# A change to a kernel

A Trainium2 kernel in raw Bass. Each change is traced through the code before it is run; then its result is given, and at the end why.

## The inputs

From the reference program:

~~~python
kernel_name = 'mk_seq_preln_d1_jaxref_r8_1b1e2f'
_drawn_inputs = setup_inputs
def setup_inputs(seed: int=0):
    np.random.seed(seed)
    _w = jnp.asarray
    def _L0_attn_setup():
        import jax, jax.numpy as jnp
        import numpy as np
        B, T, D = (2, 256, 128)
        H = 16
        HD = D // H
        key = jax.random.key(seed)
        ks = jax.random.split(key, 6)
        s = D ** (-0.5)
        x = jax.random.normal(ks[0], (B, T, D), dtype=jnp.float32)
        Wq = jax.random.normal(ks[1], (D, D), dtype=jnp.float32) * s
        Wk = jax.random.normal(ks[2], (D, D), dtype=jnp.float32) * s
        Wv = jax.random.normal(ks[3], (D, D), dtype=jnp.float32) * s
        Wo = jax.random.normal(ks[4], (D, D), dtype=jnp.float32) * s
        bo = jnp.zeros((D,), dtype=jnp.float32)
        return {'x': x, 'Wq': Wq, 'Wk': Wk, 'Wv': Wv, 'Wo': Wo, 'bo': bo}
    _L0_attn_in = _L0_attn_setup()
    def _L0_ffn_setup():
        import jax, jax.numpy as jnp
        import numpy as np
        TEMPERATURE = 1.0
        TOPK = 2
        key = jax.random.key(seed)
        ks = jax.random.split(key, 6)
        S, B, H, F, E = (256, 4, 128, 512, 8)
        x = jax.random.normal(ks[0], (S, B, H), dtype=jnp.float32)
        gate_w = jax.random.normal(ks[1], (E, H), dtype=jnp.float32) * (1.0 / np.sqrt(H))
        w1 = jax.random.normal(ks[2], (E, H, F), dtype=jnp.float32) * (1.0 / np.sqrt(H))
        b1 = jnp.zeros((E, F), dtype=jnp.float32)
        w2 = jax.random.normal(ks[3], (E, F, H), dtype=jnp.float32) * (1.0 / np.sqrt(F))
        b2 = jnp.zeros((E, H), dtype=jnp.float32)
        return {'x': x, 'gate_w': gate_w, 'w1': w1, 'b1': b1, 'w2': w2, 'b2': b2}
    _L0_ffn_in = _L0_ffn_setup()
    _d = {'L0_attn_x': _L0_attn_in['x'], 'L0_attn_Wq': _L0_attn_in['Wq'], 'L0_attn_Wk': _L0_attn_in['Wk'], 'L0_attn_Wv': _L0_attn_in['Wv'], 'L0_attn_Wo': _L0_attn_in['Wo'], 'L0_attn_bo': _L0_attn_in['bo'], 'L0_ffn_gate_w': _L0_ffn_in['gate_w'], 'L0_ffn_w1': _L0_ffn_in['w1'], 'L0_ffn_b1': _L0_ffn_in['b1'], 'L0_ffn_w2': _L0_ffn_in['w2'], 'L0_ffn_b2': _L0_ffn_in['b2']}
    _x0 = _d['L0_attn_x']
    _d['L0_attn_x'] = jax.random.normal(jax.random.fold_in(jax.random.key(seed), 1), (8, 512, 128), dtype=_x0.dtype)
    del _x0
    return _d
def setup_inputs(seed=0):
    import zlib
    import numpy as np
    out = dict(_drawn_inputs(seed))
    spreads = {'L0_attn_bo': (0.0, 0.1), 'L0_ffn_b1': (0.0, 0.274), 'L0_ffn_b2': (0.0, 0.1)}
    factors = {}
    for name, (base, spread) in spreads.items():
        noise = np.random.default_rng([zlib.crc32(name.encode()), seed]).standard_normal(out[name].shape)
        drawn = base * np.exp(spread * noise) if base else spread * noise
        out[name] = jnp.asarray(drawn.astype(out[name].dtype))
    for name, factor in factors.items():
        out[name] = (out[name] * factor).astype(out[name].dtype)
    return out
~~~

## The kernel

This version passes the check below. Parts that the changes do not touch are left out, as marked.

~~~python
from contextlib import ExitStack
import concourse.bass as bass
from concourse import mybir
F32 = mybir.dt.float32
BF16 = mybir.dt.bfloat16
U32 = mybir.dt.uint32
I32 = mybir.dt.int32
ALU = mybir.AluOpType
ACT = mybir.ActivationFunctionType
AX_X = mybir.AxisListType.X
P = 128
BATCH, T, D = 8, 512, 128
HEADS = 16
HD = D // HEADS
CH = T // P
TILES = BATCH * CH
GROUPS = 4
GH = HEADS // GROUPS
STEPS = BATCH * GROUPS
# ... lines 20 to 29 left out
E, F, TOPK = 8, 512, 2
FC = F // P
HALVES = 2
HTILES = TILES // HALVES
# ... lines 34 to 39 stand in the diff
DIGITS = ROUND + 3
SLOTS_UP = ROUNDS * ROUND + DIGITS
STATIC0 = BATCH // 2 + 1
STATS = (STATIC0, 0)
# ... lines 44 to 53 stand in the diff
    + [[(2, h, 0), (0, h, 3 * P)] for h in range(GH)]
    + [[(1, h, 0), (1, h + 1, 2 * P)] for h in range(0, GH, 2)]
# ... lines 56 to 60 left out
PT_COLS = GH * 10 * P
def at_least(eng, sem, n):
    if not isinstance(n, int) or n > 0:
        eng.wait_ge(sem, n)
def there(i):
    return not isinstance(i, int) or i < SLOTS
def at(b, g, step):
    return isinstance(b, int) and divmod(b * GROUPS + g, GROUPS) == step
# ... lines 69 to 81 left out
def layer(nc, x, wq, wk, wv, wo, bo, gate_w, w1, b1, w2, b2, out):
    with ExitStack() as ctx:
        def sb(name, shape, dt=F32):
            return ctx.enter_context(nc.sbuf_tensor(name, shape, dt))
        def ps(name, shape):
            return ctx.enter_context(nc.psum_tensor(name, shape, F32))
        def sem(name):
            return ctx.enter_context(nc.semaphore(name))
        def sems(name, n):
            return [sem(f"{name}{i}") for i in range(n)]
        x_all = sb("x_all", [P, TILES, D])
        stats = sb("stats", [P, TILES, 6])
        mean = sb("mean", [P, TILES])
        rstd = sb("rstd", [P, TILES])
# ... lines 96 to 103 left out
        identf = sb("identf", [P, P])
# ... lines 105 to 107 left out
        xn = sb("xn", [P, 2, CH, D])
        xnT = sb("xnT", [P, 2, T])
        qrest = sb("qrest", [P, 2, T])
# ... lines 111 to 117 stand in the diff
        Qs = sb("Qs", [P, GROUPS, GH, T], BF16)
        Ks = sb("Ks", [P, GROUPS, GH, T], BF16)
        Vs = sb("Vs", [P, GROUPS, CH, GH, VW])
        PT = sb("PT", [P, PT_COLS])
# ... lines 122 to 125 left out
        Os = sb("Os", [P, 2, T])
# ... lines 127 to 129 left out
        w2_sb = sb("w2_sb", [P, E, FC, D])
        b2_b = sb("b2_b", [P, E * D])
        gate_rows = sb("gate_rows", [E, D])
# ... lines 133 to 139 stand in the diff
        cst = sb("cst", [P, E + HTILES + SLOTS_UP])
        back = cst[:, 0:E]
        starts = cst[:, E:E + HTILES]
# ... lines 143 to 146 left out
        rmax, rz = sb("rmax", [P, HTILES]), sb("rz", [P, HTILES])
        picks = sb("picks", [P, E, HTILES], BF16)
        tot, inc, pos, rank = (sb(n, [P, E, HTILES]) for n in ("tot", "inc", "pos", "rank"))
        need = sb("need", [P, E, HTILES])
# ... lines 151 to 171 stand in the diff
        psT = ps("psT", [P, 4, 512])
# ... lines 173 to 175 left out
        x_in, w_in, wo_in, gate_in = sems("x_in", BATCH), sem("w_in"), sem("wo_in"), sem("gate_in")
        wperm, consts, const_step = sem("wperm"), sem("consts"), sem("const_step")
        slots_set, rows_cleared = sem("slots_set"), sem("rows_cleared")
        ln = sem("ln")
        var_done, std_done = sem("var_done"), sem("std_done")
        xn_ready, xT_ready, xT_copied = sems("xn_ready", 2), sems("xT_ready", 2), sems("xT_copied", 2)
        qkv_ready, first_parts, rests, second_parts, v_copied = (
            sems(n, 2) for n in ("qkv_ready", "first_parts", "rests", "second_parts", "v_copied"))
        qsplit_done, ksplit_done = sems("qsplit_done", 2), sems("ksplit_done", 2)
        q_stored, k_stored = sems("q_stored", 2), sems("k_stored", 2)
        xb_done = sem("xb_done")
        qk_loaded, shift_loaded = sems("qk_loaded", GROUPS), sems("shift_loaded", GROUPS)
        v_loaded = sem("v_loaded")
        scores_ready, scores_used = sems("scores_ready", 2), sems("scores_used", 2)
        shift_step, shift_split = sem("shift_step"), sems("shift_split", 2)
        shiftT_ready, shiftT_copied = sem("shiftT_ready"), sem("shiftT_copied")
        prob_ready, prob_done, masked = sems("prob_ready", 2), sems("prob_done", 2), sem("masked")
        pv_done = sems("pv_done", CH)
# ... lines 194 to 200 stand in the diff
        xn2_ready, xn2T_ready, xn2T_copied, scoresT_ready, scoresT_copied, logits_ready, logits_kept = (
            sem(n) for n in ("xn2_ready", "xn2T_ready", "xn2T_copied", "scoresT_ready", "scoresT_copied",
                             "logits_ready", "logits_kept"))
# ... lines 204 to 212 stand in the diff
        CLEAR = 5
        CLEARS = HALVES * BATCH * 16
# ... lines 215 to 217 left out
        def turns_of(eng, body):
            repeat(eng, FULL, body)
            for k in range(FULL, ROUNDS):
                body(k)
        block = ctx.enter_context(nc.Block())
        @block.sync
        def _(sp):
            x_v = x.rearrange("b (c p) d -> b p c d", p=P)
            sp.dma_start(x_all[:, 0:CH, :], x_v[0]).then_inc(x_in[0], 16)
            for dst, src in ((wq_sb, wq), (wk_sb, wk), (wv_sb, wv)):
                sp.dma_start(dst[:, :], src).then_inc(w_in, 16)
            for b in range(1, BATCH):
                sp.dma_start(x_all[:, b * CH:(b + 1) * CH, :], x_v[b]).then_inc(x_in[b], 16)
# ... lines 231 to 243 left out
            def store_parts(pair, u):
                b = pair * 2 + u
                sp.wait_ge(qsplit_done[u], pair + 1)
# ... lines 247 to 249 left out
                sp.wait_ge(ksplit_done[u], pair + 1)
                sp.dma_start(k_dram[b].rearrange("i g r t -> (g r) i t"), kparts[:, u, :, :]).then_inc(k_stored[u], 16)
            store_parts(0, 0)
            store_parts(0, 1)
            sp.wait_ge(q_stored[0], Q_STORES)
            sp.wait_ge(k_stored[0], K_STORES)
            sp.wait_ge(slots_set, GROUPS)
            sp.wait_ge(rows_cleared, 2)
# ... lines 258 to 261 left out
            for u in range(2):
# ... lines 263 to 271 stand in the diff
                sp.wait_ge(shiftT_copied, s + 1)
                sp.dma_start(Qs[SHIFT0:SHIFT0 + SHIFTS, g, :, :],
                             shiftT[:, g % 2, :].unsqueeze(1).to_broadcast([SHIFTS, GH, T])).then_inc(shift_loaded[g], 16)
            def step(b, g, last):
# ... lines 276 to 278 left out
                if g == 0:
                    sp.dma_start(w1_sb[:, bass.ds(b, 1), :].rearrange("p a f -> p (a f)"), w1[b]).then_inc(moe_in, 16)
# ... lines 281 to 285 left out
                if not last:
                    sp.wait_ge(prob_ready[1], (s + 1) * (NPROB // 2))
                    load_qk(b + 1, g)
            load_shift(0, 0)
            with sp.Fori(0, BATCH - 1) as b:
                for g in range(GROUPS):
# ... lines 292 to 324 stand in the diff
            def own_wait():
                pool.sem_inc(pool_turn, 1)
            pool.memset(identf[:, :], 0.0).then_inc(const_step, 1)
# ... lines 328 to 331 left out
            for m in (identf, identb):
                pool.affine_select(out=m[:, :], in_=m[:, :], compare_op=ALU.not_equal, fill=1.0, base=0,
                                   pattern=[[-1, P]], channel_multiplier=1).then_inc(consts, 1)
            pool.affine_select(out=mask_qk[:, :], in_=mask_qk[:, :], compare_op=ALU.is_ge, fill=NEG, base=0,
                               pattern=[[-1, P]], channel_multiplier=1).then_inc(consts, 1)
            for i in range(PARTS):
                pool.affine_select(out=own[:, :], in_=own[:, :], compare_op=ALU.not_equal, fill=1.0,
                                   base=-(SHIFT0 + i * GH), pattern=[[-1, GH]], channel_multiplier=1)\
# ... lines 340 to 344 left out
            pool.memset(Vs[:, :, :, :, :], 0.0).then_inc(const_step, 1)
# ... lines 346 to 352 stand in the diff
            pool.memset(resets[:, :, 0:1], 0.0).then_inc(sort_consts, 1)
            pool.memset(onesb[:, :], 1.0).then_inc(sort_consts, 1)
            pool.memset(ones_e[:, :], 1.0).then_inc(sort_consts, 1)
# ... lines 356 to 361 stand in the diff
            def third_k(pair, u):
# ... lines 363 to 366 left out
            def body(pair):
                for u in range(2):
                    if is_batch(*near(pair, u, -1)):
                        third_k(*near(pair, u, -1))
                    pool.wait_ge(xn_ready[u], pair + 1)
                    xs = x_all[:, bass.ts(pair * 2 + u, CH), :]
                    pool.tensor_tensor(xs, xs, bo_b[:, :].unsqueeze(1).to_broadcast([P, CH, D]), ALU.add)\
                        .then_inc(xb_done, 1)
            over_pairs(pool, body)
            third_k(BATCH // 2 - 1, 1)
            def load_v(b, g):
                own_wait()
# ... lines 379 to 382 left out
            def mask(s, i):
                for slot in sorted({n % 2 for n, task in enumerate(PROB_TASKS) if task[0] == i}):
                    done = max(n // 2 for n, task in enumerate(PROB_TASKS) if task[0] == i and n % 2 == slot) + 1
                    pool.wait_ge(prob_done[slot], s * (NPROB // 2) + done)
                own_wait()
                cols = T - i * P
                square = PT[:, PT0[i]:PT0[i] + GH * cols].rearrange("p (h n) -> p h n", h=GH)[:, :, 0:P]
                pool.affine_select(out=square, in_=square, compare_op=ALU.is_ge, fill=0.0, base=0,
                                   pattern=[[0, GH], [1, P]], channel_multiplier=-1).then_inc(masked, 1)
            def split_shift(s, g):
# ... lines 393 to 395 left out
                own_wait()
# ... lines 397 to 401 left out
                own_wait()
                pool.tensor_copy(nparts[:, par, :, 1, :], nrest[:, par, :, :]).then_inc(shift_step, 1)
# ... lines 404 to 416 stand in the diff
            pool.wait_ge(const_step, 9)
# ... lines 418 to 426 left out
            with pool.Fori(1, BATCH - 1) as b:
                for g in range(GROUPS):
# ... lines 429 to 455 stand in the diff
            for g in range(GROUPS // 2):
                act.activation(Ks[96:128, g, :, :], own[96:128, :].unsqueeze(2).to_broadcast([32, GH, T]), ACT.Copy)\
                    .then_inc(slots_set, 1)
            def root(t0, t1, n):
                act.wait_ge(var_done, n)
                act.activation(rstd[:, t0:t1], lnt[:, 3, t0:t1], ACT.Sqrt).then_inc(std_done, 1)
            def copy_xn(pair, u):
                act.wait_ge(xT_ready[u], pair + 1)
                at_least(act, qkv_ready[u], pair)
                act.activation(xnT[:, u, :], psS[:, u, :], ACT.Copy).then_inc(xT_copied[u], 1)
# ... lines 466 to 471 left out
            def body(pair):
                for u in range(2):
                    if isinstance(pair, int) and (pair, u) == (0, 1):
                        root(2 * CH, TILES, 2)
                    if is_batch(*near(pair, u, 1)):
                        copy_xn(*near(pair, u, 1))
                    if is_batch(*near(pair, u, -1)):
                        round_rests(*near(pair, u, -1))
                    act.wait_ge(qkv_ready[u], pair + 1)
                    at_least(act, q_stored[u], pair * Q_STORES)
                    at_least(act, k_stored[u], pair * K_STORES)
                    act.activation(qparts[:, u, 0, :], psT[:, 2 * u, :], ACT.Copy, scale=SCALE)
                    act.activation(kparts[:, u, 0, :], psT[:, 2 * u + 1, :], ACT.Copy).then_inc(first_parts[u], 1)
                    act.activation(v_all[:, bass.ts(pair * 2 + u, CH), :].rearrange("p c d -> p (c d)"), ps_v[u][:, :], ACT.Copy)\
                        .then_inc(v_copied[u], 1)
# ... lines 487 to 492 left out
            def exps(s, n):
                i, h0, nh = PROB_TASKS[n]
                slot, cols = n % 2, T - i * P
# ... lines 496 to 530 left out
            def step(b, g, first, last):
# ... lines 532 to 536 left out
                if not (last and g == GROUPS - 1):
                    before = None if first and g == 0 else b - (1 if g == 0 else 0)
# ... lines 539 to 574 left out
            def moe(half):
                def copy_xs(k, u):
                    k = half * (EVEN, ODD)[u] + k
                    act.wait_ge(xs_turned[u], k + 1)
                    at_least(act, h_ready[u], k)
                    act.activation(xsT[:, u, :], psS[:, u, 0:P], ACT.Copy).then_inc(xsT_copied[u], 1)
                def relu(k, u, e):
                    k = half * (EVEN, ODD)[u] + k
                    act.wait_ge(h_ready[u], k + 1)
                    at_least(act, y_ready[u], k)
                    for c in range(FC // 2):
                        last = act.activation(hT[:, u, c * P:(c + 1) * P], psT[:, 2 * u, c * P:(c + 1) * P], ACT.Relu,
                                              bias=b1T[:, bass.ds(e * FC + c, 1)])
                    last.then_inc(relu_act[u], 1)
                for i in range(3):
                    copy_xs(i // 2, i % 2)
                relu(0, 0, experts(act, half, 0)[0])
                def body(k):
                    es = experts(act, half, k)
                    for n in range(ROUND):
                        i = k * ROUND + n
                        if there(i + 1):
                            relu(k * 2 + (n + 1) // 2, (n + 1) % 2, es[n + 1])
                        if there(i + 3):
                            copy_xs(k * 2 + (n + 3) // 2, (n + 3) % 2)
                turns_of(act, body)
# ... lines 601 to 603 left out
        def _(pe):
# ... lines 605 to 614 left out
            def body(pair):
                for u in range(2):
                    if is_batch(*near(pair, u, 1)):
                        turn_xn(*near(pair, u, 1))
                    pe.wait_ge(xT_copied[u], pair + 1)
                    at_least(pe, rests[u], pair)
                    at_least(pe, v_copied[u], pair)
                    pe.matmul(psT[:, 2 * u, :], wqp[:, :], xnT[:, u, :], start=True, stop=True)
                    pe.matmul(psT[:, 2 * u + 1, :], wkp[:, :], xnT[:, u, :], start=True, stop=True)
                    for c in range(CH):
                        last = pe.matmul(ps_v[u][:, c * P:(c + 1) * P], xnT[:, u, c * P:(c + 1) * P], wv_sb[:, :],
                                         start=True, stop=True)
                    last.then_inc(qkv_ready[u], 1)
# ... lines 628 to 637 left out
            def scores(s, b, g, a):
                slot = a % 2
# ... lines 640 to 648 left out
            def probs(s, b, g, n):
                i, h0, nh = PROB_TASKS[n]
                slot, cols = n % 2, T - i * P
# ... lines 652 to 654 left out
                for k in range(nh):
                    h = h0 + k
                    bank, c0 = (k, 0) if i < 2 else (k * cols // 512, k * cols % 512)
# ... lines 658 to 679 left out
            def turn_heads(s, g, copied):
# ... lines 681 to 685 left out
                last.then_inc(headsT_ready, 1)
# ... lines 687 to 696 left out
                last.then_inc(o_ready, 1)
# ... lines 698 to 704 stand in the diff
                for i, rows in enumerate(rowsT):
                    last = pe.matmul(bank[i * 32:(i + 1) * 32, :], gateT[:, :], rows, start=True, stop=True)
# ... lines 707 to 712 left out
            def count_rows(half):
# ... lines 714 to 716 left out
                pe.matmul(psM[:, E * HTILES:2 * E * HTILES], onesb[:, :], pk, start=True, stop=True).then_inc(ranks_ready, 1)
            def step(b, g, first, last):
# ... lines 719 to 721 left out
                before = not (first and g == 0)
# ... lines 723 to 802 left out
            pe.wait_ge(logits_kept, 2)
# ... lines 804 to 814 stand in the diff
                    pe.wait_ge(w1_copied[u], k + 1)
                    at_least(pe, relu_act[u], k)
                    at_least(pe, relu_dve[u], k)
                    for c in range(FC):
                        bank, c0 = 2 * u + c // (FC // 2), c % (FC // 2) * P
                        last = pe.matmul(psT[:, bank, c0:c0 + P], w1_t[:, u, c * P:(c + 1) * P], xsT[:, u, :],
                                         start=True, stop=True)
                    last.then_inc(h_ready[u], 1)
                def contract(k, u, e):
                    k = half * (EVEN, ODD)[u] + k
                    pe.wait_ge(relu_act[u], k + 1)
                    pe.wait_ge(relu_dve[u], k + 1)
                    at_least(pe, y_copied[u], k)
                    for c in range(FC):
                        last = pe.matmul(ps_v[u][:, 0:D], hT[:, u, c * P:(c + 1) * P],
                                         w2_sb[:, bass.ds(e, 1), c, :].rearrange("p a d -> p (a d)"),
# ... lines 831 to 837 stand in the diff
                    for n in range(ROUND):
                        i = k * ROUND + n
                        if there(i + 1):
                            expand(k * 2 + (n + 1) // 2, (n + 1) % 2)
# ... lines 842 to 848 stand in the diff
                moe(half)
        @block.vector
        def _(dve):
            links = [0]
            def link(ins):
                links[0] += 1
                ins.then_inc(ln, 1)
                dve.wait_ge(ln, links[0])
            def row_stats(t0, t1):
# ... lines 858 to 865 left out
                dve.scalar_tensor_tensor(var, both, 1.0 / D, sq, ALU.mult, ALU.add).then_inc(var_done, 1)
# ... lines 867 to 900 left out
            def body(pair):
                for u in range(2):
                    start = isinstance(pair, int) and (pair, u) == (0, 0)
                    if is_batch(*near(pair, u, 2)) and not start:
                        first_norm(*near(pair, u, 2))
                    if is_batch(*near(pair, u, -1)):
                        third_q(*near(pair, u, -1))
                    dve.wait_ge(first_parts[u], pair + 1)
                    at_least(dve, ksplit_done[u], pair)
                    dve.scalar_tensor_tensor(qrest[:, u, :], psT[:, 2 * u, :], SCALE, qparts[:, u, 0, :], ALU.mult, ALU.subtract)
                    dve.tensor_tensor(krest[:, u, :], psT[:, 2 * u + 1, :], kparts[:, u, 0, :], ALU.subtract)\
                        .then_inc(rests[u], 1)
                    if start:
                        invert(2 * CH, TILES, 2)
                        first_norm(1, 0)
# ... lines 916 to 924 stand in the diff
                    slot = a % 2
                    if a == 0:
                        at_least(dve, shift_split[par], b * 2 + g // 2)
                    dve.wait_ge(scores_ready[slot], s * (NSCORE // 2) + a // 2 + 1)
# ... lines 929 to 937 left out
                    last.then_inc(scores_used[slot], 1)
            def norm(s, b, g):
                dve.wait_ge(headsT_ready, s + 1)
# ... lines 941 to 946 left out
                dve.tensor_tensor(dst, o[:, :, :, 0:HD], rsum[:, :, :].unsqueeze(3).to_broadcast([P, CH, GH, HD]),
                                  ALU.mult).then_inc(normed, 1)
            def add_attention(b):
                dve.wait_ge(o_ready, b + 1)
                xs = x_all[:, bass.ts(b, CH), :]
                dve.tensor_tensor(xs, psM[:, :].rearrange("p (c d) -> p c d", c=CH), xs, ALU.add).then_inc(x2_done, 1)
            def batch_stats(b):
                dve.wait_ge(x2_done, b + 1)
                for c in range(CH):
                    t = b * CH + c
                    last = dve.bn_stats(stats[:, bass.ds(t, 1), :].rearrange("p a s -> p (a s)"), x_all[:, t, :])
# ... lines 958 to 964 stand in the diff
                dve.wait_ge(logits_ready, half + 1)
                dve.tensor_copy(lg[:, :, :].rearrange("p (b c) e -> p b c e", c=CH),
                                psM[:, :].rearrange("p (c b e) -> p b c e", c=CH, b=BATCH // HALVES)[:, :, :, 0:E])\
# ... lines 968 to 973 left out
            def pick_best(half):
                keep_logits(half)
                link(dve.tensor_reduce(rmax[:, :], lg[:, :, :], AX_X, ALU.max))
                dve.tensor_tensor(lg[:, :, :], lg[:, :, :], wide(rmax[:, :]), ALU.subtract).then_inc(lg_done, 1)
# ... lines 978 to 983 stand in the diff
                link(dve.tensor_tensor(rt[:, :, :], rest[:, :, :], wide(rmax[:, :]), ALU.is_equal))
# ... lines 985 to 1016 left out
            def place_rows(half):
                for k, oh in enumerate((oh1, oh2)):
                    link(dve.tensor_tensor(rt[:, :, :], oh[:, :, :], pos[:, :, :].rearrange("p e t -> p t e"), ALU.mult))
                    link(dve.tensor_reduce(dstf[:, :], rt[:, :, :], AX_X, ALU.add))
                    link(dve.tensor_copy(place[:, half, k, :], dstf[:, :]))
# ... lines 1022 to 1027 stand in the diff
                for d in reversed(digit[:-2]):
                    link(dve.scalar_tensor_tensor(packed[:, :], packed[:, :], float(E), d, ALU.mult, ALU.add))
                dve.tensor_copy(turns[:, half, :], packed[:, :]).then_inc(routed, 1)
            def step(b, g, first, last):
                s = b * GROUPS + g
                ahead = (s + 2, b + (g + 2) // GROUPS, (g + 2) % GROUPS)
# ... lines 1034 to 1040 stand in the diff
                if more:
# ... lines 1042 to 1048 stand in the diff
                    row_stats(0, HTILES)
                if more:
# ... lines 1051 to 1092 left out
            def moe(half):
                def copy_w1(k, u, e):
                    k = half * (EVEN, ODD)[u] + k
                    at_least(dve, h_ready[u], k)
                    dve.tensor_copy(w1_t[:, u, :], w1_sb[:, bass.ds(e, 1), :].rearrange("p a f -> p (a f)"))\
                        .then_inc(w1_copied[u], 1)
                def relu(k, u, e):
                    k = half * (EVEN, ODD)[u] + k
                    dve.wait_ge(h_ready[u], k + 1)
# ... lines 1102 to 1106 left out
                    last.then_inc(relu_dve[u], 1)
                def copy_y(k, u, e):
                    k = half * (EVEN, ODD)[u] + k
                    dve.wait_ge(y_ready[u], k + 1)
# ... lines 1111 to 1119 stand in the diff
                    es = experts(dve, half, k)
                    for n in range(ROUND):
                        i = k * ROUND + n
                        if there(i + 1):
                            relu(k * 2 + (n + 1) // 2, (n + 1) % 2, es[n + 1])
                        if there(i + 3):
# ... lines 1126 to 1146 stand in the diff
def kernel(**inputs):
# ... lines 1148 to 1161 left out
~~~

## The check

Each version is built for the chip and then run in the instruction-level simulator with its race detector on. The run must end, and the outputs must be finite and agree with the reference within bounds. A version can fail by a data race, a semaphore race, a deadlock, NaN or inf, wrong values, a read of memory that it has not written, or a refusal by the build. The simulator fills memory that was never written with NaN and refuses most reads of bytes that still belong to an earlier tile.

## Change 1, to the kernel above

~~~diff
--- before.py
+++ after.py
@@ -34,6 +34,9 @@
 HPAIRS = BATCH // HALVES // 2
 SLOTS = (HTILES * P * TOPK + E * (P - 1)) // P
 EVEN, ODD = (SLOTS + 1) // 2, SLOTS // 2
+TOKEN, BEST = D, D + 1
+XW = D + 2
+YROWS = HTILES * P * 2
 ROUND = 4
 ROUNDS = -(-SLOTS // ROUND)
 FULL = (SLOTS - 5) // ROUND
@@ -44,10 +47,11 @@
 RSTD = (STATIC0, 1)
 TURN = {(STATIC0, 2): (0, 1), (STATIC0, 3): (2, 3)}
 GATE = (STATIC0 + 1, 1)
-PICK = ((STATIC0 + 1, 2), (STATIC0 + 1, 3))
-COUNT = (STATIC0 + 1, 3)
-ROUTE = ((STATIC0 + 2, 0), (STATIC0 + 2, 1))
+PICK = (STATIC0 + 1, 2)
+COUNT = (STATIC0 + 1, 2)
+ROUTE = ((STATIC0 + 1, 3), (STATIC0 + 2, 0))
 WEIGHTS = (STATIC0 + 2, 2)
+SCATTER = {(STATIC0 + 2, 2): 3, (STATIC0 + 2, 3): 3}
 EARLY = (BATCH - 1) * CH
 SCORE_TASKS = (
     [[(3, h, 0)] for h in range(GH)]
@@ -111,7 +115,7 @@
         krest = sb("krest", [P, 2, T])
         rows3T = sb("rows3T", [P, T])
         scoresT = sb("scoresT", [P, T])
-        zeros = sb("zeros", [P, D])
+        pad_row = sb("pad_row", [P, XW])
         qparts = sb("qparts", [P, 2, PARTS, T], BF16)
         kparts = sb("kparts", [P, 2, PARTS, T], BF16)
         v_all = sb("v_all", [P, TILES, D])
@@ -133,7 +137,7 @@
         gateT = sb("gateT", [P, P // CH])
         b1_rows = sb("b1_rows", [E * FC, P])
         b1T = sb("b1T", [P, E * FC])
-        xn2 = sb("xn2", [P, TILES, D])
+        xn2 = sb("xn2", [P, TILES, XW])
         tri = sb("tri", [P, P], BF16)
         onesb = sb("onesb", [P, P], BF16)
         ints = sb("ints", [P, E + HTILES + SLOTS_UP], I32)
@@ -151,21 +155,25 @@
         nt, ends, base = (sb(n, [P, E]) for n in ("nt", "ends", "base"))
         past = sb("past", [P, SLOTS_UP, E])
         eidf = sb("eidf", [P, SLOTS_UP])
+        slot_expert = sb("slot_expert", [P, HALVES, SLOTS_UP])
         packed = sb("packed", [P, ROUNDS])
+        token2i = sb("token2i", [P, TILES + 1], I32)
+        xs_t = sb("xs_t", [P, ROUND, XW])
+        y_row = sb("y_row", [P, ROUND], I32)
         turns = sb("turns", [P, HALVES, ROUNDS], I32)
         dstf = sb("dstf", [P, HTILES])
         place = sb("place", [P, HALVES, TOPK, HTILES], I32)
         wgt = sb("wgt", [P, HALVES, TOPK, HTILES])
-        xs_t = Os[:, 0, 0:2 * D].rearrange("p (u d) -> p u d", u=2)
         xsT = Os[:, 0, 2 * D:4 * D].rearrange("p (u d) -> p u d", u=2)
         y_t = Os[:, 1, 0:2 * D].rearrange("p (u d) -> p u d", u=2)
         rowsT = [xn[:, 0, :, :].rearrange("p c d -> p (c d)"), xn[:, 1, :, :].rearrange("p c d -> p (c d)"),
                  xnT[:, 1, :], rows3T[:, :]]
         w1_t = qrest
         hT = krest
-        yg = [v_all[:, :, :], PT[:, 0:TILES * D].rearrange("p (t d) -> p t d", d=D)]
-        xs_dram = [nc.dram_tensor(f"sorted_x{i}", [SLOTS * P, D], F32, kind="Internal").ap() for i in range(HALVES)]
-        ys_dram = [nc.dram_tensor(f"sorted_y{i}", [SLOTS * P, D], F32, kind="Internal").ap() for i in range(HALVES)]
+        yg = [v.rearrange("p (t k d) -> p t k d", t=HTILES, k=TOPK)
+              for v in (v_all[:, :, :].rearrange("p t d -> p (t d)"), PT[:, 0:TILES * D])]
+        xs_dram = [nc.dram_tensor(f"sorted_x{i}", [SLOTS * P, XW], F32, kind="Internal").ap() for i in range(HALVES)]
+        ys_dram = [nc.dram_tensor(f"rows_y{i}", [YROWS, D], F32, kind="Internal").ap() for i in range(HALVES)]
         q_dram = nc.dram_tensor("q_parts", [BATCH, GROUPS, PARTS, HD * GH, T], BF16, kind="Internal").ap()
         k_dram = nc.dram_tensor("k_parts", [BATCH, PARTS, GROUPS, HD * GH, T], BF16, kind="Internal").ap()
         psS = ps("psS", [P, 2, 512])
@@ -194,7 +202,7 @@
         heads_copied, headsT_ready, rsum_done, normed = (sem(n) for n in ("heads_copied", "headsT_ready", "rsum_done", "normed"))
         attnT_ready, attnT_copied, o_ready, x2_done = (sem(n) for n in ("attnT_ready", "attnT_copied", "o_ready", "x2_done"))
         gate_padded = sem("gate_padded")
-        out_done, pool_turn = sem("out_done"), sem("pool_turn")
+        out_done, pool_turn, sp_turn = sem("out_done"), sem("pool_turn"), sem("sp_turn")
         moe_in, smallT, smallT_copied = sem("moe_in"), sem("smallT"), sem("smallT_copied")
         zeros_set, xs_cleared = sem("zeros_set"), sem("xs_cleared")
         iotas, cst_done, sort_consts = sem("iotas"), sem("cst_done"), sem("sort_consts")
@@ -204,9 +212,12 @@
         stats_done = sem("stats_done")
         lg_done, exp_done, picks_done, ranks_ready, ranks_kept, routed = (
             sem(n) for n in ("lg_done", "exp_done", "picks_done", "ranks_ready", "ranks_kept", "routed"))
-        scattered, gathered, combined = sems("scattered", HALVES), sems("gathered", HALVES), sems("combined", HALVES)
-        xs_loaded, xs_turned, xsT_copied, w1_copied, h_ready, relu_act, relu_dve, y_ready, y_copied, y_stored = (
-            sems(n, 2) for n in ("xs_loaded", "xs_turned", "xsT_copied", "w1_copied", "h_ready",
+        scattered, combined = sems("scattered", HALVES), sem("combined")
+        results_loaded, best_added = sems("results_loaded", BATCH), sem("best_added")
+        tokens_set, row_found = sem("tokens_set"), sem("row_found")
+        xs_loaded = sems("xs_loaded", ROUND)
+        xs_turned, xsT_copied, w1_copied, h_ready, relu_act, relu_dve, y_ready, y_copied, y_stored = (
+            sems(n, 2) for n in ("xs_turned", "xsT_copied", "w1_copied", "h_ready",
                                  "relu_act", "relu_dve", "y_ready", "y_copied", "y_stored"))
         QK_LOADS = (1 + PARTS) * 16
         Q_STORES, K_STORES = GROUPS * 16, 16
@@ -263,9 +274,10 @@
                 sp.wait_ge(q_stored[u], Q_STORES * BATCH // 2)
                 sp.wait_ge(k_stored[u], K_STORES * BATCH // 2)
             def clear(half, slot, n):
-                sp.dma_start(xs_dram[half].rearrange("(p n) d -> p n d", p=P)[:, bass.ds(slot, n), :],
-                             zeros[:, :].unsqueeze(1).to_broadcast([P, n, D])).then_inc(xs_cleared, 16)
+                sp.dma_start(xs_dram[half].rearrange("(n p) d -> p n d", p=P)[:, bass.ds(slot, n), :],
+                             pad_row[:, :].unsqueeze(1).to_broadcast([P, n, XW])).then_inc(xs_cleared, 16)
             sp.wait_ge(zeros_set, 1)
+            sp.wait_ge(tokens_set, 1)
             for half in range(HALVES):
                 clear(half, (BATCH - 1) * CLEAR, SLOTS - (BATCH - 1) * CLEAR)
             def load_shift(s, g):
@@ -292,33 +304,39 @@
                     step(b, g, False)
             for g in range(GROUPS):
                 step(BATCH - 1, g, True)
+            def load_results(half):
+                for u in range(2):
+                    sp.wait_ge(y_stored[u], (half + 1) * (EVEN, ODD)[u] * 16)
+                for b in range(BATCH // HALVES):
+                    rows = ys_dram[half][b * CH * P * 2:(b + 1) * CH * P * 2, :].rearrange("(t p k) d -> p t (k d)", p=P, k=TOPK)
+                    sp.dma_start(yg[half][:, b * CH:(b + 1) * CH, :, :].rearrange("p t k d -> p t (k d)"), rows)\
+                        .then_inc(results_loaded[half * (BATCH // HALVES) + b], 16)
             def moe(half):
-                def load(i, k, u):
-                    at_least(sp, xs_turned[u], half * (EVEN, ODD)[u] + k)
-                    sp.dma_start(xs_t[:, u, :], xs_dram[half][bass.ts(i, P), :]).then_inc(xs_loaded[u], 16)
-                def store(i, k, u):
-                    sp.wait_ge(y_copied[u], half * (EVEN, ODD)[u] + k + 1)
-                    sp.dma_start(ys_dram[half][bass.ts(i, P), :], y_t[:, u, :]).then_inc(y_stored[u], 16)
+                before = [-(-(SLOTS - n) // ROUND) * half for n in range(ROUND)]
+                def load(i, k, n):
+                    u = n % 2
+                    tiles = half * (EVEN, ODD)[u] + k * 2 + n // 2 - 1
+                    if isinstance(k, int) and k == 0:
+                        tiles = half * (EVEN, ODD)[u]
+                    at_least(sp, xs_turned[u], tiles)
+                    sp.sem_inc(sp_turn, 1)
+                    at_least(sp, row_found, half * SLOTS + (k * ROUND + n - ROUND + 1 if not (isinstance(k, int) and k == 0) else 0))
+                    sp.sem_inc(sp_turn, 1)
+                    sp.dma_start(xs_t[:, n, :], xs_dram[half][bass.ts(i, P), :]).then_inc(xs_loaded[n], 16)
                 sp.wait_ge(scattered[half], TOPK * HTILES * 16)
-                sp.wait_ge(headsT_ready, STEPS)
-                for i in range(5):
-                    load(i, i // 2, i % 2)
                 def body(k):
                     for n in range(ROUND):
-                        i = k * ROUND + n
-                        if there(i):
-                            store(i, k * 2 + n // 2, n % 2)
-                        if there(i + 5):
-                            load(i + 5, k * 2 + (n + 5) // 2, (n + 5) % 2)
+                        if there(k * ROUND + n):
+                            load(k * ROUND + n, k, n)
                 turns_of(sp, body)
-            for half in range(HALVES):
-                moe(half)
+            moe(0)
+            load_results(0)
+            moe(1)
+            load_results(1)
             o_v = out.rearrange("b (c p) d -> b p c d", p=P)
-            for half in range(HALVES):
-                for b in range(BATCH // HALVES):
-                    sp.wait_ge(combined[half], (b + 1) * CH)
-                    bb = half * (BATCH // HALVES) + b
-                    sp.dma_start(o_v[bb], x_all[:, bb * CH:(bb + 1) * CH, :]).then_inc(out_done, 16)
+            for b in range(BATCH):
+                sp.wait_ge(combined, (b + 1) * CH)
+                sp.dma_start(o_v[b], x_all[:, b * CH:(b + 1) * CH, :]).then_inc(out_done, 16)
             sp.wait_ge(out_done, 16 * BATCH)
         @block.gpsimd
         def _(pool):
@@ -346,7 +364,7 @@
             pool.wait_ge(const_step, 8)
             pool.memset(Vs[:, :, :, :, HD:HD + 1], 1.0).then_inc(const_step, 1)
             pool.memset(gateT[:, :], 0.0).then_inc(gate_padded, 1)
-            pool.memset(zeros[:, :], 0.0).then_inc(zeros_set, 1)
+            pool.memset(pad_row[:, 0:D], 0.0).then_inc(zeros_set, 1)
             pool.memset(tri[:, :], 0.0).then_inc(const_step, 1)
             pool.memset(resets[:, :, :], 1.0).then_inc(sort_consts, 1)
             pool.wait_ge(sort_consts, 1)
@@ -356,6 +374,8 @@
             pool.wait_ge(const_step, 10)
             pool.affine_select(out=tri[:, :], in_=tri[:, :], compare_op=ALU.is_ge, fill=1.0, base=0,
                                pattern=[[-1, P]], channel_multiplier=1).then_inc(sort_consts, 1)
+            pool.iota(token2i[:, 0:TILES], pattern=[[0, HALVES], [2 * P, HTILES]], base=0, channel_multiplier=2).then_inc(iotas, 1)
+            pool.iota(token2i[:, TILES:], pattern=[[0, 1]], base=2 * P * HTILES, channel_multiplier=2).then_inc(iotas, 1)
             pool.iota(ints[:, 0:E], pattern=[[1, E]], base=-E, channel_multiplier=0).then_inc(iotas, 1)
             pool.iota(ints[:, E:E + HTILES], pattern=[[P, HTILES]], base=0, channel_multiplier=0).then_inc(iotas, 1)
             pool.iota(ints[:, E + HTILES:], pattern=[[1, SLOTS_UP]], base=0, channel_multiplier=0).then_inc(iotas, 1)
@@ -404,13 +424,26 @@
                 pool.wait_ge(shift_step, s * 3 + 3)
                 pool.tensor_tensor(nparts[:, par, :, 2, :], nrest[:, par, :, :], nparts[:, par, :, 1, :], ALU.subtract)\
                     .then_inc(shift_split[par], 1)
+            def scatter(half, number):
+                t, k = number // TOPK, number % TOPK
+                pool.indirect_dma_start(
+                    out=xs_dram[half], out_offset=bass.IndirectOffsetOnAxis(ap=place[:, half, k, t:t + 1], axis=0),
+                    in_=xn2[:, half * HTILES + t, :], in_offset=None).then_inc(scattered[half], 16)
+            sent = [0]
             def step(b, g, first, last):
                 s = b * GROUPS + g
+                early = SCATTER.get((b, g), 0) if isinstance(b, int) else 0
+                if early and not sent[0]:
+                    pool.wait_ge(routed, 1)
+                    pool.wait_ge(xs_cleared, CLEARS)
                 mask(s, 0)
                 if not (first and g == 0) and not (last and g > 0):
                     pool.wait_ge(pv_done[CH - 1], s)
                     load_v(b + (g + 3) // GROUPS, (g + 3) % GROUPS)
                 for i in range(1, CH):
+                    for _ in range(early // (CH - 1) + (i <= early % (CH - 1))):
+                        scatter(0, sent[0])
+                        sent[0] += 1
                     mask(s, i)
                 if not (last and g >= 2):
                     split_shift(s + 2, (g + 2) % GROUPS)
@@ -429,27 +462,30 @@
                     step(b, g, False, False)
             for g in range(GROUPS):
                 step(BATCH - 1, g, False, True)
-            def scatter(half):
-                pool.wait_ge(routed, half + 1)
-                pool.wait_ge(xs_cleared, CLEARS)
-                for t in range(HTILES):
-                    for k in range(TOPK):
-                        pool.indirect_dma_start(
-                            out=xs_dram[half], out_offset=bass.IndirectOffsetOnAxis(ap=place[:, half, k, t:t + 1], axis=0),
-                            in_=xn2[:, half * HTILES + t, :], in_offset=None).then_inc(scattered[half], 16)
-            def gather(half):
-                for u in range(2):
-                    pool.wait_ge(y_stored[u], (half + 1) * (EVEN, ODD)[u] * 16)
-                for t in range(HTILES):
-                    for k in range(TOPK):
-                        pool.indirect_dma_start(
-                            out=yg[half][:, k * HTILES + t, :], out_offset=None, in_=ys_dram[half],
-                            in_offset=bass.IndirectOffsetOnAxis(ap=place[:, half, k, t:t + 1], axis=0))\
-                            .then_inc(gathered[half], 16)
-            for half in range(HALVES):
-                scatter(half)
-            for half in range(HALVES):
-                gather(half)
+            def store_y(half, k, n):
+                u = n % 2
+                pool.wait_ge(y_copied[u], half * (EVEN, ODD)[u] + k * 2 + n // 2 + 1)
+                own_wait()
+                pool.indirect_dma_start(
+                    out=ys_dram[half], out_offset=bass.IndirectOffsetOnAxis(ap=y_row[:, n:n + 1], axis=0),
+                    in_=y_t[:, u, :], in_offset=None, bounds_check=HTILES * P * 2 - 1, oob_is_err=False)\
+                    .then_inc(y_stored[u], 16)
+            for number in range(sent[0], TOPK * HTILES):
+                scatter(0, number)
+            for k in range(ROUNDS):
+                for n in range(ROUND):
+                    if there(k * ROUND + n):
+                        store_y(0, k, n)
+                    number = (k - 1) * ROUND + n
+                    if 0 <= number < TOPK * HTILES:
+                        if number == 0:
+                            pool.wait_ge(routed, 2)
+                        scatter(1, number)
+            def body(k):
+                for n in range(ROUND):
+                    if there(k * ROUND + n):
+                        store_y(1, k, n)
+            turns_of(pool, body)
         @block.scalar
         def _(act):
             act.wait_ge(const_step, 7)
@@ -698,7 +734,7 @@
             def turn_rows(b, bank):
                 pe.wait_ge(xn2_ready, b + 1)
                 for c in range(CH):
-                    last = pe.transpose(bank[:, c * P:(c + 1) * P], xn2[:, b * CH + c, :], identf[:, :])
+                    last = pe.transpose(bank[:, c * P:(c + 1) * P], xn2[:, b * CH + c, 0:D], identf[:, :])
                 last.then_inc(xn2T_ready, 1)
             def score_experts(half, bank):
                 pe.wait_ge(xn2T_copied, (half + 1) * (BATCH // HALVES))
@@ -804,11 +840,11 @@
             count_rows(1)
             pe.wait_ge(ranks_kept, HALVES)
             def moe(half):
-                def turn_xs(k, u):
-                    k = half * (EVEN, ODD)[u] + k
-                    pe.wait_ge(xs_loaded[u], (k + 1) * 16)
-                    at_least(pe, xsT_copied[u], k)
-                    pe.transpose(psS[:, u, 0:P], xs_t[:, u, :], identf[:, :]).then_inc(xs_turned[u], 1)
+                def turn_xs(k, n):
+                    u = n % 2
+                    pe.wait_ge(xs_loaded[n], (-(-(SLOTS - n) // ROUND) * half + k + 1) * 16)
+                    at_least(pe, xsT_copied[u], half * (EVEN, ODD)[u] + k * 2 + n // 2)
+                    pe.transpose(psS[:, u, 0:P], xs_t[:, n, 0:D], identf[:, :]).then_inc(xs_turned[u], 1)
                 def expand(k, u):
                     k = half * (EVEN, ODD)[u] + k
                     pe.wait_ge(xsT_copied[u], k + 1)
@@ -831,7 +867,7 @@
                                          start=(c == 0), stop=(c == FC - 1))
                     last.then_inc(y_ready[u], 1)
                 for i in range(3):
-                    turn_xs(i // 2, i % 2)
+                    turn_xs(0, i)
                 expand(0, 0)
                 def body(k):
                     es = experts(pe, half, k)
@@ -842,7 +878,7 @@
                         if there(i):
                             contract(k * 2 + n // 2, n % 2, es[n])
                         if there(i + 3):
-                            turn_xs(k * 2 + (n + 3) // 2, (n + 3) % 2)
+                            turn_xs(k + (n + 3) // ROUND, (n + 3) % ROUND)
                 turns_of(pe, body)
             pe.wait_ge(moe_in, (1 + 2 * E) * 16)
             for half in range(HALVES):
@@ -916,9 +952,12 @@
             over_pairs(dve, body)
             third_q(BATCH // 2 - 1, 1)
             dve.wait_ge(xb_done, BATCH)
-            dve.wait_ge(iotas, 3)
+            dve.wait_ge(iotas, 5)
             dve.wait_ge(sort_consts, 5)
             link(dve.tensor_copy(cst[:, :], ints[:, :]))
+            dve.tensor_copy(xn2[:, :, TOKEN], token2i[:, 0:TILES])
+            dve.memset(pad_row[:, BEST:], 1.0)
+            dve.tensor_copy(pad_row[:, TOKEN:BEST], token2i[:, TILES:]).then_inc(tokens_set, 1)
             def maxima(s, b, g, tasks):
                 par = g % 2
                 for a in tasks:
@@ -958,7 +997,7 @@
                 last.then_inc(stats_done, 1)
             def normalise(b):
                 for t in range(b * CH, (b + 1) * CH):
-                    last = dve.tensor_scalar(xn2[:, t, :], x_all[:, t, :], mean[:, t:t + 1], rstd[:, t:t + 1],
+                    last = dve.tensor_scalar(xn2[:, t, 0:D], x_all[:, t, :], mean[:, t:t + 1], rstd[:, t:t + 1],
                                              ALU.subtract, ALU.mult)
                 last.then_inc(xn2_ready, 1)
             def keep_logits(half):
@@ -978,6 +1017,7 @@
                 dve.wait_ge(lg_done, half + 1)
                 link(dve.tensor_scalar(rt[:, :, :], lg[:, :, :], 0.0, None, ALU.is_equal))
                 pick_first(oh1)
+                dve.tensor_copy(xn2[:, half * HTILES:(half + 1) * HTILES, BEST], rz[:, :])
             def pick_second(half):
                 link(dve.scalar_tensor_tensor(rest[:, :, :], oh1[:, :, :], NEG, lg[:, :, :], ALU.mult, ALU.add))
                 link(dve.tensor_reduce(rmax[:, :], rest[:, :, :], AX_X, ALU.max))
@@ -1022,6 +1062,7 @@
                 link(dve.tensor_tensor(past[:, :, :], wide(slot_no), across(ends[:, :], SLOTS_UP), ALU.is_ge))
                 link(dve.tensor_reduce(eidf[:, :], past[:, :, :], AX_X, ALU.add))
                 link(dve.tensor_scalar(eidf[:, :], eidf[:, :], float(E - 1), None, ALU.min))
+                dve.tensor_scalar(slot_expert[:, half, :], eidf[:, :], float(-E), None, ALU.add)
                 digit = [eidf[:, n:n + ROUND * ROUNDS].rearrange("p (k n) -> p k n", n=ROUND)[:, :, 0]
                          for n in range(DIGITS)]
                 link(dve.scalar_tensor_tensor(packed[:, :], digit[-1], float(E), digit[-2], ALU.mult, ALU.add))
@@ -1034,7 +1075,7 @@
                 more = not (last and g >= 2)
                 if g == 1 and not first:
                     add_attention(b - 1)
-                if at(b, g, PICK[0]):
+                if at(b, g, PICK):
                     pick_best(0)
                 if at(b, g, ROUTE[0]):
                     keep_ranks(0)
@@ -1042,7 +1083,7 @@
                     maxima(*ahead, range(5))
                 if not (first and g == 0):
                     norm(s - 1, b - (1 if g == 0 else 0), (g + 3) % GROUPS)
-                if at(b, g, PICK[1]):
+                if at(b, g, PICK):
                     pick_second(0)
                 if at(b, g, STATS):
                     dve.wait_ge(stats_done, BATCH // HALVES)
@@ -1111,9 +1152,19 @@
                     at_least(dve, y_stored[u], k * 16)
                     dve.tensor_tensor(y_t[:, u, :], ps_v[u][:, 0:D], b2_b[:, bass.ts(e, D)], ALU.add)\
                         .then_inc(y_copied[u], 1)
+                def find_rows(k, n):
+                    dve.wait_ge(xs_loaded[n], (-(-(SLOTS - n) // ROUND) * half + k + 1) * 16)
+                    dve.scalar_tensor_tensor(y_row[:, n:n + 1], xs_t[:, n, BEST:XW],
+                                             slot_expert[:, half, bass.ds(k * ROUND + n, 1)], xs_t[:, n, TOKEN:BEST],
+                                             ALU.not_equal, ALU.add).then_inc(row_found, 1)
                 es = experts(dve, half, 0)
                 copy_w1(0, 0, es[0])
                 copy_w1(0, 1, es[1])
+                if half:
+                    for u in range(2):
+                        dve.wait_ge(y_stored[u], (EVEN, ODD)[u] * 16)
+                find_rows(0, 0)
+                find_rows(0, 1)
                 relu(0, 0, es[0])
                 copy_w1(1, 0, es[2])
                 def body(k):
@@ -1126,21 +1177,31 @@
                             copy_w1(k * 2 + (n + 3) // 2, (n + 3) % 2, es[n + 3])
                         if there(i):
                             copy_y(k * 2 + n // 2, n % 2, es[n])
+                        if there(i + 2):
+                            find_rows(k + (n + 2) // ROUND, (n + 2) % ROUND)
                         if half == 0 and isinstance(k, int) and i < 3:
                             (rank_rows, place_rows, weights)[i](1)
+                        if half == 1 and n in (1, 3) and not (isinstance(k, int) and k >= HTILES // 2):
+                            combine(0, k * 2 + n // 2, None)
                 turns_of(dve, body)
-            def combine(half):
-                dve.wait_ge(gathered[half], TOPK * HTILES * 16)
-                for t in range(HTILES):
-                    xt = x_all[:, half * HTILES + t, :]
-                    link(dve.scalar_tensor_tensor(xt, yg[half][:, t, :], wgt[:, half, 0, t:t + 1], xt, ALU.mult, ALU.add))
-                    dve.scalar_tensor_tensor(xt, yg[half][:, HTILES + t, :], wgt[:, half, 1, t:t + 1], xt,
-                                             ALU.mult, ALU.add).then_inc(combined[half], 1)
+            def combine(half, t, batch):
+                if batch is None:
+                    if isinstance(t, int) and t == 0:
+                        for b in range(BATCH // HALVES):
+                            dve.wait_ge(results_loaded[b], 16)
+                else:
+                    dve.wait_ge(results_loaded[batch], 16)
+                tile = half * HTILES + t
+                xt = x_all[:, bass.ds(tile, 1), :].rearrange("p a d -> p (a d)")
+                results = [yg[half][:, bass.ds(t, 1), k, :].rearrange("p a d -> p (a d)") for k in range(TOPK)]
+                dve.scalar_tensor_tensor(xt, results[0], wgt[:, half, 0, bass.ds(t, 1)], xt, ALU.mult, ALU.add).then_inc(best_added, 1)
+                dve.wait_ge(best_added, tile + 1)
+                dve.scalar_tensor_tensor(xt, results[1], wgt[:, half, 1, bass.ds(t, 1)], xt, ALU.mult, ALU.add).then_inc(combined, 1)
             dve.wait_ge(moe_in, (1 + 2 * E) * 16)
             for half in range(HALVES):
                 moe(half)
-            for half in range(HALVES):
-                combine(half)
+            for t in range(HTILES):
+                combine(1, t, (HTILES + t) // CH)
 _INS = ["L0_attn_x", "L0_attn_Wq", "L0_attn_Wk", "L0_attn_Wv", "L0_attn_Wo", "L0_attn_bo",
         "L0_ffn_gate_w", "L0_ffn_w1", "L0_ffn_b1", "L0_ffn_w2", "L0_ffn_b2"]
 _OUTS = [((BATCH, T, D), "float32")]
~~~

### Trace

1. Hunks in order.
- Constants: `TOKEN, BEST` = 128, 129, `XW` = 130, `YROWS` = 4096; `PICK`, `COUNT` = (6,2), `ROUTE` = ((6,3),(7,0)), `SCATTER` at (7,2), (7,3).
- Buffers: `pad_row`, `xn2` and `xs_dram` widened to XW, `slot_expert`, `token2i`, `y_row`; `xs_t` becomes its own four-slot tensor; `yg` and `ys_dram` get a new layout.
- New semaphores: `sp_turn`, `results_loaded`, `best_added`, `tokens_set`, `row_found`, four `xs_loaded`, one `combined`.
- SP: `clear` from `pad_row`, new `load`, `load_results`; `store` and the `headsT_ready` wait are removed.
- Pool: two iotas, early `scatter`, indirect `store_y`; `gather` is removed.
- PE: `turn_rows` on 0:D, `turn_xs` over four slots.
- DVE: token column, BEST column, `slot_expert`, `find_rows`, `combine` moved.

2. Constants. HTILES = 16, SLOTS = (4096+1016)//128 = 39, EVEN 20, ODD 19, ROUNDS 10, FULL 8, STATIC0 = 5. `xs_loaded[n]` counts 10, 10, 10, 9 loads per half, the same expression on PE and DVE. `CLEARS` = 256: two printed clears plus 14 in left-out lines.

3. Do the moved static steps still fire? `at` and `SCATTER.get` need an integer b. The printed Pool and SP loops are `Fori` up to BATCH-1, so b = 7 is an integer, and (7,2), (7,3) give `early` = 3: one scatter for each i of 1..3, six in all, 26 afterwards. The loops of PE and DVE are left out.

4. Does `PICK` = `COUNT` = (6,2) deadlock? DVE runs `pick_best`, `maxima`, `norm`, `pick_second` in that step; PE's `count_rows` position within its step is left out. In the passing code `PICK[1]` and `COUNT` shared (6,3), with `keep_ranks` one step later; these three move one step earlier, while `pick_best` stays at (6,2). The deciding PE lines are not printed.

5. Early Pool wait. At (7,2) Pool waits `routed` ≥ 1, raised by `place_rows(0)` near `ROUTE[1]` = (7,0), and `xs_cleared` ≥ 256. SP's last clears fall in step b = 6 or 7 in left-out lines; the formula `(BATCH - 1) * CLEAR` points to the seven loop trips, which end before b = 7. No cycle is visible.

6. Who writes `pad_row` before `clear`? Pool writes 0:D (`zeros_set`); DVE memsets BEST and then copies TOKEN with `tokens_set`. SP waits on both. The memset has no increment of its own; the Trainium skill's page "PSUM — Partial Sum Buffer" calls the VectorE queue strict FIFO, and the later instruction's increment is relied on. But SP now waits on `tokens_set` before `load_shift(0,0)`; DVE raises it after `xb_done`, `iotas` 5 and `sort_consts` 5, all independent of those SP loads. Closed.

7. `xn2` extra columns. TOKEN is written early, BEST in `pick_best`; the scatter follows `routed`, raised later on DVE. The copy `dve.tensor_copy(xn2[..., BEST], rz[:, :])` follows `pick_first(oh1)`, whose body is left out. If its last use of `rz` is linked, the read is safe. The later overwrite of `rz` in `pick_second` is a write after read on the same engine, with linked instructions in between.

8. `slot_expert`: reads `eidf` after a `link`; it is read by `find_rows` after other linked instructions. For half 1, `place_rows(1)` runs at i = 1 of `moe(0)`, if i is an integer; k is tested by `isinstance(k, int)`, so `repeat` peels k = 0. Values: `back` = -8..-1 and `slot_expert` = e-8, so equality with `rz` is plausible. Pad rows: BEST = 1.0 never matches, token 4096+2p+1 exceeds `bounds_check` 4095 and is dropped. Real rows land at 256t+2p+k, matching `(t p k)`.

9. Does `load` overwrite `xs_t[:, n]` too early? Slot i-4 must be transposed and read by `find_rows`. Transposes of parity u through slot i-4 number 2k+n//2-1: for i = 4, 1; for i = 38 (k 9, n 2), 18+1-1 = 18, and slot 34 is the 18th even slot. `row_found` ≥ i-3 covers slot i-4. For k = 0 of half 1: `xs_turned` 20/19 and `row_found` 39. Closed.

10. Does `find_rows` overwrite `y_row[:, n]` while a store still reads it? `find_rows` for slot i+2 overwrites the column of slot i-2. It follows `copy_y` of slot i, which has `at_least(dve, y_stored[u], k * 16)` with k the number of earlier slots of that parity, so the store of i-2 is complete. Each parity has one store in flight, since store i needs `y_copied` of i. For half 1 the `if half:` waits 320 and 304 cover the start. Closed.

11. Does the store see `y_row` written? `store_y` waits only `y_copied`, not `row_found`. `find_rows` of slot i is issued on DVE two slots before `copy_y` of i, and the increment belongs to that later instruction of the same FIFO engine. For slot 1 likewise. The order rests on in-order completion, as with unsignalled writes such as `qrest` before `rests`; it is a moderate risk.

12. Removed wait `sp.wait_ge(headsT_ready, STEPS)`. It guarded `xs_t` in `Os`; `xs_t` is now separate. `xsT` and `y_t` still alias `Os`, but they depend on PE's `turn_xs`, which comes after all attention work on PE. Closed.

13. `yg[0]` = `v_all`, loaded after all half-0 stores; what `load_v` reads on Pool was consumed by PE earlier. `yg[1]` = `PT`, likewise free. `ys_dram` is fully written, as each token has two picks.

14. Deadlock in Pool's half 0? `scatter(1, 0)` comes at k = 1, n = 0 and waits `routed` ≥ 2, raised at DVE i = 1, which needs only `copy_y` of slots 0 and 1. Numbers 0..31 come from k = 1..8. `xn2` half 1 precedes `routed` 2. `place` for half 1 is linked. Closed.

15. `combine(0, ...)` inside `moe(1)`. It runs for k = 0..7, n in (1,3): t = 2k, 2k+1, sixteen tiles. The wait on `results_loaded[0..3]` occurs only for integer t = 0, so it needs k = 0 peeled by `repeat`; the passing code's `i < 3` branch requires the same and proves it. SP issues `load_results(0)` before `moe(1)`, so no cycle arises. `best_added` ≥ tile+1 counts 1..32, and `combined` counts tiles in order, matching `(b + 1) * CH`. `wgt` half 1 is written at i = 2 of `moe(0)`.

16. Operand legality. Inside a dynamic loop, `wgt[:, half, 0, bass.ds(t, 1)]` is a register-offset pointer scalar, and `xt` and the `yg` slice use dynamic offsets on three operands; whether the builder allows this, or runs out of registers, the Trainium skill does not say. `place[..., t:t+1]` is used only in static Python loops. The int32 `y_row` output comes from small exact values. `load` has two register waits separated by `sp.sem_inc`, so the DMA carries no extra wait. Rows of 520 bytes are element-aligned. About nine semaphores are added net; SBUF grows by about 3 KiB per partition, and the total cannot be formed.

17. Weighing. No printed line yields a certain fault. The riskiest new access is the indirect store reading `y_row` and the overwrite of that column; `at_least(dve, y_stored[u], k * 16)` closes the overwrite and the wait on `y_copied` closes the read. Remaining risks, in order: an unsignalled DVE write or the `rz` read flagged as a race, a refusal for space or dynamic operands, a cycle in the moved steps. The forecast is a pass.

Verdict before the run: it passes the check (chance of passing: 57 in 100).

### Result

The version passed the check.

## Why change 1 passed

A near version failed with a data race:

~~~text
RaceCondition: Single-core race (core 0)
WRITE(rows_y0) without proper synchronization with prior op WRITE(rows_y0) that updates y_stored0 to 304, but this WRITE only waited on y_stored0 >= 288. Both are SDMA packets (numbered per (queue, engine) ring, over the whole run, in the order their producers registered them): prior is packet #100 on SWDGE queue 0 (qPoolDynamic) engine 5; current is packet #101 on SWDGE queue 0 (qPoolDynamic) engine 5: same ring (engine 5), but no packet from #100 up to (not including) #101 carries DMB or WB, and a bit on the later packet itself orders nothing before it. Remedy: DMB or WB on the earlier packe [cut]
[cut]
~~~

From that version to this one (the hunks that bear on the fault; 8 others are left out):

~~~diff
--- before.py
+++ after.py
@@ -37,5 +37,5 @@
 TOKEN, BEST = D, D + 1
 XW = D + 2
-YROWS = (HTILES + 1) * P * 2
+YROWS = HTILES * P * 2
 ROUND = 4
 ROUNDS = -(-SLOTS // ROUND)
@@ -457,19 +469,17 @@
                 pool.indirect_dma_start(
                     out=ys_dram[half], out_offset=bass.IndirectOffsetOnAxis(ap=y_row[:, n:n + 1], axis=0),
-                    in_=y_t[:, u, :], in_offset=None).then_inc(y_stored[u], 16)
-            pool.wait_ge(routed, 1)
-            pool.wait_ge(xs_cleared, CLEARS)
-            for t in range(HTILES):
-                for k in range(TOPK):
-                    scatter(0, t, k)
+                    in_=y_t[:, u, :], in_offset=None, bounds_check=HTILES * P * 2 - 1, oob_is_err=False)\
+                    .then_inc(y_stored[u], 16)
+            for number in range(sent[0], TOPK * HTILES):
+                scatter(0, number)
             for k in range(ROUNDS):
                 for n in range(ROUND):
                     if there(k * ROUND + n):
                         store_y(0, k, n)
-                    t = (k - 1) * ROUND // TOPK + n // TOPK
-                    if k >= 1 and t < HTILES:
-                        if (t, n) == (0, 0):
+                    number = (k - 1) * ROUND + n
+                    if 0 <= number < TOPK * HTILES:
+                        if number == 0:
                             pool.wait_ge(routed, 2)
-                        scatter(1, t, n % TOPK)
+                        scatter(1, number)
             def body(k):
                 for n in range(ROUND):
~~~

The weakest place is the indirect store in `store_y`. The rule, from the Trainium skill's page "DMA: Bandwidth & Descriptors" and from the message alike: two DMAs that write the same bytes are unordered, even on one ring, unless the later one's issue is ordered after the earlier one's completion, as by a wait, direct or through another engine, on its completion semaphore; the message also names a DMB or WB bit on the earlier packet as a remedy.

A store waits only on `y_copied[u]`. Through `at_least(dve, y_stored[u], k * 16)` this orders stores of one parity, not an even slot against the odd slot after it.

Real rows land at 256t+2p+k, once each. Pad rows in partition p all carry index 4096+2p+1. The near version had `YROWS = (HTILES + 1) * P * 2` = 4352 and no bound, so every slot with padding in partition p wrote that same row of `rows_y0`.

The message fits: the prior write raises `y_stored0` to 304 = 19·16, the 19th even store, slot 36. The later write knew only 288 = 18 stores. That is likely slot 37, as slot 38 would have inherited 304.

This version has `YROWS` = 4096 and `bounds_check=HTILES * P * 2 - 1, oob_is_err=False`. Pad indices 4097 to 4351 exceed 4095 and are dropped, so no row has two writers. Behaviour on the chip: not run.

The trace in hindsight. Step 8 decided it: pad index "4096+2p+1 exceeds `bounds_check` 4095 and is dropped". It treated this as addressing only; no step asked whether even and odd stores share a destination row, and step 17 ranked `y_row` riskiest instead.

Step 16 is false in "About nine semaphores are added net": 14 are added (1+8+3 new, 2 more `xs_loaded`) and 3 go (two `gathered`, one `combined`), net 11. Step 14's "needs only `copy_y` of slots 0 and 1" is too narrow: `find_rows` of slots 2 and 3, which waits on `xs_loaded`, also precedes `place_rows(1)` on DVE; its conclusion stands, since those loads wait on no store of Pool.

Steps 2, 3, 4, 5, 7, 8, 13 and 15 rested on left-out lines or a guess. The pass settles, for the build and the simulator only, the unsignalled DVE writes, the `rz` read, space, dynamic operands and the moved steps.

To carry over. When a plain store becomes an indirect store with several DMAs in flight, work out the destination index of padding rows too, and check that no two unordered DMAs can write the same row. A shared spare row is such a write, unless a bound drops it or it is ordered after the earlier DMA's completion, as by a wait on that DMA's semaphore.
